# A change to a kernel

A Trainium2 kernel in raw Bass. Each change is traced through the code before it is run; then its result is given, and at the end why.

## The inputs

From the reference program:

~~~python
kernel_name = 'mk_gnn_ffn_d2_gnn_r16_70a71f'
~~~

The reference program's inputs, by name, type and shape:

~~~text
x: float32 [6250, 256]
src: int32 [100000]
dst: int32 [100000]
edge_attr_64: float32 [100000, 64]
L0_gnn_u: float32 [64, 128]
L0_gnn_W1: float32 [448, 512]
L0_gnn_b1: float32 [512]
L0_gnn_W2: float32 [512, 256]
L0_gnn_b2: float32 [256]
L0_ffn_Wr: float32 [256, 8]
L0_ffn_br: float32 [8]
L0_ffn_W1: float32 [8, 256, 512]
L0_ffn_b1: float32 [8, 512]
L0_ffn_W2: float32 [8, 512, 256]
L0_ffn_b2: float32 [8, 256]
L0_ffn_gamma: float32 [256]
L0_ffn_beta: float32 [256]
L1_gnn_W: float32 [256, 256]
L1_ffn_gate_w: float32 [256, 8]
L1_ffn_gate_b: float32 [8]
L1_ffn_w1: float32 [8, 256, 1024]
L1_ffn_b1: float32 [8, 1024]
L1_ffn_w2: float32 [8, 1024, 256]
L1_ffn_b2: float32 [8, 256]
~~~

## The kernel

This version passes the check below. Parts that the changes do not touch are left out, as marked.

~~~python
import concourse.bass as bass
from concourse import mybir
from contextlib import ExitStack
NODES, EDGES, D, DE, DG = 6250, 100000, 256, 64, 128
P = 125
T, ET = NODES // P, EDGES // P
GT = 2
G, N = T // GT, GT * P
EB = 10
B = ET // EB
K = 5
HID0, HID1, HID2 = 512, 512, 1024
E, CAP = 8, 977
SLOTS = 1000
ST = SLOTS // P
HB = B // 2
CB = (4, 12, 8, 8, 8, 20, 12, 8)
CFIRST = tuple(sum(CB[:c]) for c in range(len(CB)))
CLAST = tuple(CFIRST[c] + CB[c] - 1 for c in range(len(CB)))
GA = 14
BR = 128
TB = -(-NODES // BR)
CG = tuple(-(-((EB * P * n + TB * (BR - 1)) // BR) // GA) for n in CB)
GFIRST = tuple(sum(CG[:c]) for c in range(len(CB)))
NGA = sum(CG)
CW = DE + 1
RW = CW + 2
PB = 7
ND = 5
DB = CFIRST[ND]
CAPS = (2, 3, 2, 2, 2)
RANGES = ((288, (0, 1), 0), (352, (2,), 0), (464, (3,), 0), (304, (4,), 0), (304, (4,), 304))
# ... lines 33 to 45 left out
HB0 = 2 * DB
# ... lines 47 to 52 left out
NV = 4
# ... lines 54 to 64 left out
HW = EB // 2
MEAN, RSTD, PROB = range(D, D + 3)
XW = D + 3
# ... lines 68 to 72 left out
class Steps:
    def __init__(self, sem=None):
        self.sem, self.base, self.k = sem, 0, 0
    def up(self):
        self.k += 1
        return 1
    def value(self):
        return self.base + self.k
def in_turns(eng, steps, body, total, head, tail, unit, first=0):
# ... lines 82 to 93 left out
    steps.base, steps.k = start + (total - tail - first - head) * per, 0
# ... lines 95 to 103 left out
def build(nc, a, out):
    f32, f32r, bf16, i32, u32 = mybir.dt.float32, mybir.dt.float32r, mybir.dt.bfloat16, mybir.dt.int32, mybir.dt.uint32
    ALU, ACT, AX = mybir.AluOpType, mybir.ActivationFunctionType, mybir.AxisListType.X
    ctx = ExitStack()
    with ctx:
        def sb(name, shape, dt=f32):
            return ctx.enter_context(nc.sbuf_tensor(name, shape, dt))
# ... lines 111 to 113 left out
        def area(name, shape):
            place[name] = -(-nc.sbuf_base // 32) * 32
# ... lines 116 to 127 stand in the diff
        x_area = area("x", [128, T * D])
        x = x_area[0:P, :].rearrange("p (t d) -> p t d", t=T)
        big = area("big", [128, T * D])
        mid = area("mid", [128, 10240])
        hT = area("hT", [128, 2, 8, N])
# ... lines 133 to 150 stand in the diff
        ones = ones_all[0:P, :]
        iota_f = sb("lo_iota", [128, 2 * P])
        lo_iota = iota_f[0:P, :]
# ... lines 154 to 201 left out
        ps = ctx.enter_context(nc.psum_tensor("ps", [128, 8, 512], f32))
        lo_near, hi_near, one_near = ps[:, 7, 256:256 + BR], ps[0:P, 7, 256 + BR:256 + BR + T], ps[0:P, 7, 256 + BR + T:257 + BR + T]
        def cut(area, rows, at, size):
            return area[0:rows, at:at + size], at + size
        rowb, o = cut(big, P, 0, 2 * EB * P)
        S, o = cut(big, P, o, 2 * EB * P)
        SL, o = cut(big, P, o, EB * P)
        SL = SL.rearrange("p (t q) -> p t q", t=EB)
# ... lines 210 to 216 stand in the diff
        src_lo = hT[0:P, 1, 4:8, :].rearrange("p m n -> p (m n)")[:, 0:ET]
        z = hT[:, 0, 4:8, :].rearrange("p m n -> p (m n)")
        bk_ends, o = cut(ends, P, KEPT, TB + 1)
        bk_cnt, o = cut(ends, P, o, TB)
        sevens, o = cut(ends, TB, o, E)
# ... lines 222 to 226 left out
        place_words, o = cut(ends, 1, o, WP * NGA)
        place_words = place_words.bitcast(i32)
        step_off, o = cut(ends, TB, o, 2)
        dst_i = big[0:P, 9800:9800 + DB * EB].bitcast(i32)
        dst_p = big[0:P, 10200:10200 + DB * EB]
# ... lines 232 to 241 stand in the diff
        node_hot = node_hot.rearrange("p (s t q) -> p s t q", s=2, t=GA)
        ohl, o = cut(big, P, o, CT * P)
        ohh, o = cut(big, P, o, CT * T)
# ... lines 245 to 272 left out
        wB2_hi = over("wB2_hi", "mid", 6144, [128, 8, D])
        xB_hi = over("xB_hi", "mid", 8192, [128, 2, 2, N])
        xB_lo = over("xB_lo", "mid", 9192 + 24, [128, 2, 2, N])
        h0_whole = ends[:, 0:2 * 8 * N].rearrange("p (s m n) -> p s m n", s=2, m=8)
        h0_lo = over("h0_lo", "ends", 0, [128, 2, 8, N])
# ... lines 278 to 290 stand in the diff
        node_sel = node_sel.bitcast(bf16).rearrange("p (s t q) -> p s t q", s=2, t=5)
        dst_rel, o = cut(mid, BR, o, TB * sum(STEP_TILES))
        less_base, o = cut(mid, BR, o, len(RANGES) + 1)
# ... lines 294 to 304 left out
        at_words = at_words.bitcast(i32)
        range_words, o = cut(hT_flat, 1, o, len(RANGES) + 1)
# ... lines 307 to 324 stand in the diff
        g50 = xg[:, :, :, :].rearrange("p s t d -> p (s t d)")[:, 0:16 * T].rearrange("p (k t) -> p k t", k=16)
        prob = row3[:, :, PROB - D]
        acc_gate = wk_area[0:P, 0:2 * T * E].rearrange("p (t c e) -> p t c e", t=T, c=2)
        x_gate = yb[:, :, :, :].rearrange("p s t d -> p (s t d)")[:, 0:T * E]
# ... lines 329 to 335 left out
        in_row, o = cut(ends, P, o, T * E)
        tiles_before, o = cut(ends, P, o, T * E)
        expert_hot, o = cut(ends, P, o, T * E // 2)
        assert o <= KEPT
# ... lines 340 to 357 stand in the diff
        xT_lo = over("xT_lo", "x", 4000, [128, 2, 2, N])
        h_whole = x_area[:, 5000:5000 + 8 * N].rearrange("p (m n) -> p m n", m=8)
        w1_hi = [over("w1_hi0", "x", 7000, [128, 2, HID2]), over("w1_hi1", "big", XE, [128, 2, HID2])]
        w2_hi = [over("w2_hi0", "x", 7000 + 2 * HID2, [128, 8, D]), over("w2_hi1", "big", XE + 2 * HID2, [128, 8, D])]
# ... lines 362 to 364 left out
        nanw = mid[0:P, 8192:8192 + 4 * GT * D].rearrange("p (k t d) -> p k t d", k=4, t=GT)
        x_in = a["x"].rearrange("(t p) d -> p t d", p=P)
        out_v = out.rearrange("(t p) d -> p t d", p=P)
# ... lines 368 to 375 stand in the diff
        x3_v = x3_rows.rearrange("(t p) d -> p t d", p=P)
        s_dve, s_pool = sem("dve_steps"), sem("pool_steps")
# ... lines 378 to 381 left out
        s_col, s_put = sem("low_column_set"), [sem(f"edge_rows_put{k}") for k in range(NV)]
        s_csel, s_cmm = sem("count_onehots_set"), sem("counts_in_psum")
        s_srow, s_hot2, s_a2 = [sem(f"sorted_rows_in{i}") for i in range(NS)], sem("node_onehots_set"), sem("bucket_sums_in_psum")
        s_const = sem("constants_set")
        s_keep, s_kset = sem("sorted_ends_copied"), sem("sorted_ends_placed")
        s_rawT = sem("ends_transposed")
        s_va = [sem(f"edge_attr_in{k}") for k in range(NV)]
# ... lines 389 to 399 left out
        s_kept, s_back, s_xhi, s_xlo, s_hBhi, s_hBlo = sem("ends_kept"), sem("ends_back"), sem("xn_hi"), sem("xn_lo"), sem("ffn0_hidden_hi"), sem("ffn0_hidden_lo")
# ... lines 401 to 406 left out
        s_onto, s_offs, s_gk, s_pair, s_acc = sem("window_select_set"), sem("window_offsets_set"), [sem(f"half_block_gathered{i}") for i in range(4)], sem("window_sums_in_psum"), sem("window_sums_added")
        s_idx = sem("step_indices_set")
# ... lines 409 to 414 left out
        s_hot, s_from = sem("slot_onehots_set"), sem("slot_indices_set")
        s_xe, s_wE = [sem(f"slot_rows_in{i}") for i in range(2)], [sem(f"wE_in{i}") for i in range(2)]
# ... lines 417 to 430 left out
        s_tabs, TABS = s_t1, G
# ... lines 432 to 437 stand in the diff
        s_tp, TP = [s_bA, s_bAset], 1
        QN = E * ST // GT
        QE = ST // GT
# ... lines 441 to 450 left out
        def _(sp):
            steps = Steps()
            def load_ends(c):
                sp.dma_start(src_i[:, CFIRST[c] * EB:(CLAST[c] + 1) * EB], src_in[c]).then_inc(s_src[min(c, 1)], 16)
                if c < ND:
                    sp.dma_start(dst_i[:, CFIRST[c] * EB:(CLAST[c] + 1) * EB], dst_in[c]).then_inc(s_src[min(c, 1)], 16)
            def load_block(b):
                c, k = chunk_of(b), b % NV
                if b >= NV:
                    sp.wait_ge(s_put[k], 16 * EB * (b // NV))
# ... lines 461 to 473 left out
            sp.wait_ge(s_zreg[0], 16 * CG[0])
# ... lines 475 to 480 left out
            sp.dma_start(h_parts[NODES:TB * BR, :], z[0:TB * BR - NODES, 0:2 * D]).then_inc(s_kept, 16)
# ... lines 482 to 494 left out
            sp.wait_ge(s_hxw, 16 * G)
# ... lines 496 to 502 stand in the diff
            in_turns(sp, steps, load_hidden, G, 0, 3, 2, first=2)
            sp.wait_ge(s_kept, 48)
# ... lines 505 to 514 left out
                                 a["L0_ffn_b1"][bass.ds(e, 1)].rearrange("a (c p) -> p (a c)", p=128)).then_inc(s_wB, 16)
                sp.dma_start(b2rows[:, k, :], a["L0_ffn_b2"][bass.ds(e, 1)]).then_inc(s_b2r, 16)
# ... lines 517 to 523 stand in the diff
                    sp.dma_start(hp_v[p, bass.ds(g * GT, GT), :], h_part_r[p, :, :, :].bitcast(f32).rearrange("p t k d -> p t (k d)")).then_inc(s_hw[1], 16)
            in_turns(sp, steps, store_h, G, 2, 3, 2)
            sp.dma_start(tab_in, tab_kept).then_inc(s_back, 16)
            sp.dma_start(kept_dst, sorted_ends[:, 1, :]).then_inc(s_back, 16)
            sp.dma_start(kept_lo, sorted_ends[:, 0, :]).then_inc(s_back, 16)
            for k in range(2):
                sp.wait_ge(s_hw[k], PW * G)
            def load_h(r, h, q, i, slot):
                if not (isinstance(i, int) and q + 12 * i < 3):
                    sp.wait_ge(s_prod, PROD + q + 12 * i - 2)
                sp.dma_start(h_in_r[:, slot].bitcast(f32).rearrange("p k d -> p (k d)"), h_parts.rearrange("(b p) d -> b p d", p=BR)[bass.ds(h, 1)].rearrange("a p d -> p (a d)")).then_inc(s_hin[slot], 16)
# ... lines 535 to 584 left out
            with nc.allow_non_contiguous_dma(reason="three columns of the experts' rows"):
                for p in ROW_PARTS:
                    sp.dma_start(x3_v[p, :, D:XW], row3[p]).then_inc(s_prob, 16)
            for i in range(2):
                sp.wait_ge(s_rows[i], PW * ((G + 1 - i) // 2))
            for k in range(OUT_COPIES):
                n = slice(k * NODES // OUT_COPIES, (k + 1) * NODES // OUT_COPIES)
                sp.dma_start(out[n, :], x3_rows[n, 0:D]).then_inc(s_base, 16)
# ... lines 593 to 599 left out
                sp.wait_ge(s_sc[s], 16 * GT * QN // 2)
            sp.wait_ge(s_base, 16 * OUT_COPIES)
# ... lines 602 to 607 stand in the diff
                act.dma_start(sorted_z[0][:, j * GA * RW:(j + 1) * GA * RW], z[:, 0:GA * RW]).then_inc(s_zreg[ZSEM[0]], 16)
            def low_column(b):
                c, k, n = chunk_of(b), b % NV, slice(b * EB, (b + 1) * EB)
                if b == CFIRST[c]:
                    act.wait_ge(s_pos, c + 1)
                if b >= NV:
                    act.wait_ge(s_put[k], 16 * EB * (b // NV))
# ... lines 615 to 621 stand in the diff
                act.dma_start(sorted_z[1][:, j * GA * RW:(j + 1) * GA * RW], z[:, 0:GA * RW]).then_inc(s_zreg[ZSEM[1]], 16)
            def row(name):
# ... lines 624 to 787 left out
            for k in range(2):
                h = slice(k * HID1, (k + 1) * HID1)
                act.activation(wB1_hi[:, :, h], wB1[:, :, h], ACT.Copy).then_inc(s_wBhi, 1)
            x_hi(0, 0)
            for k in range(2):
                h = slice(4 * k, 4 * k + 4)
                act.activation(wB2_hi[:, h, :], wB2[:, h, :], ACT.Copy, scale=wcol[:, k:k + 1]).then_inc(s_wBhi, 1)
# ... lines 795 to 800 left out
                h_copy(g, g % 2)
# ... lines 802 to 808 stand in the diff
                for i in range(HW):
                    i_ = act.activation(onto[:, slot, i, :], lo_iota[:, 0:WN], ACT.Abs, bias=not_dst[:, bass.ds((HB0 + hb) * HW + i, 1)])
                i_.then_inc(s_offs, 1)
                act.wait_ge(s_offs, hb + 1)
                act.activation(onto[:, slot], onto[:, slot], ACT.Relu, bias=1.0, scale=-1.0).then_inc(s_onto, 1)
            def adjacency_copy(r, q, i):
# ... lines 815 to 818 left out
                act.activation(adj[:, s, 0:w], ps[:, 2 + s, 0:w], ACT.Copy).then_inc(s_adje, 1)
# ... lines 820 to 830 left out
            def copy_turn(r, i):
                for m in range(4):
# ... lines 833 to 840 left out
                    hb = r * 16 + i * 4 + m + 2
# ... lines 842 to 853 left out
            def msg_copy(b, s=None):
# ... lines 855 to 859 left out
                act.activation(ms[:, s].rearrange("p (h t) d -> p h (t d)", h=5), ps[0:P, 0:5, :], ACT.Copy).then_inc(s_mcp, 1)
            def acc_gate_copy(g, s=None):
                s = g % 2 if s is None else s
                act.wait_ge(s_accT, ACCT + g + 1)
                act.activation(acc_gate[:, bass.ds(g * GT, GT)], ps[0:P, 2 * s:2 * s + 2, 0:2 * IW].rearrange("p t (c n) -> p t c n", c=2)[:, :, :, 128:IW], ACT.Copy).then_inc(s_l3, 1)
            def gate_copy(g, s=None):
                s = g % 2 if s is None else s
# ... lines 867 to 873 stand in the diff
                act.wait_ge(s_accT, ACCT + 1)
                act.activation(gate_sum, ps[0:P, 5, 0:E], ACT.Copy)
                in_turns(act, Steps(), acc_gate_copy, G, 2, 1, 2)
            with act.Else():
# ... lines 878 to 885 left out
                act.activation(gate_sum, ps[0:P, 5, 0:E], ACT.Copy).then_inc(s_t3e, 1)
            act.wait_ge(s_gate, 1)
            act.activation(gate[:, 3, :], gate[:, 1, :], ACT.Exp).then_inc(s_e1x, 1)
            for c in range(T // EB):
# ... lines 890 to 892 left out
                act.activation(token_parts[:, c % 2, :, 1, :], hi_hot[:, c % 2], ACT.Copy, scale=one_up).then_inc(s_tp[0], 1)
            def split_weights(e, es, k):
                act.activation(weight_piece(k, w1_hi[es], w2_hi[es]), weight_piece(k, w1E[:, es], w2E[:, es]), ACT.Copy).then_inc(s_whi, 1)
# ... lines 896 to 938 left out
        def _(pool):
            steps = Steps()
            nc.gpsimd.memset(ident[:, :], 0.0).then_inc(s_pool, steps.up())
            nc.gpsimd.memset(not_first[:, :], 0.0).then_inc(s_pool, steps.up())
            nc.gpsimd.memset(before[:, :], 0.0).then_inc(s_pool, steps.up())
            nc.gpsimd.memset(ones_all[:, :], 1.0).then_inc(s_pool, steps.up())
            nc.gpsimd.memset(neg_half[:, :], -0.5).then_inc(s_pool, steps.up())
            for k in range(NV):
                nc.gpsimd.memset(va[k][:, :, DE:CW], 1.0).then_inc(s_pool, steps.up())
            nc.gpsimd.iota(iota_i[:, :], [[1, 2 * P]], base=0, channel_multiplier=0).then_inc(s_pool, steps.up())
            pool.wait_ge(s_pool, steps.value())
            nc.gpsimd.affine_select(out=ident[:, :], in_=ident[:, :], compare_op=ALU.not_equal, fill=1.0, base=0,
                                    pattern=[[-1, 128]], channel_multiplier=1).then_inc(s_pool, steps.up())
            nc.gpsimd.affine_select(out=before[:, :], in_=before[:, :], compare_op=ALU.is_ge, fill=1.0, base=0,
                                    pattern=[[-1, P]], channel_multiplier=1).then_inc(s_pool, steps.up())
            nc.gpsimd.affine_select(out=not_first[:, :], in_=not_first[:, :], compare_op=ALU.is_ge, fill=1.0, base=0,
                                    pattern=[[1, P]], channel_multiplier=-1).then_inc(s_pool, steps.up())
            nc.gpsimd.tensor_copy(iota_f[:, :], iota_i[:, :]).then_inc(s_pool, steps.up())
            nc.gpsimd.tensor_copy(hi_iota[:, :], iota_i[0:P, 0:T]).then_inc(s_pool, steps.up())
            nc.gpsimd.tensor_copy(e_iota[:, :], iota_i[0:P, 0:E]).then_inc(s_pool, steps.up())
            pool.wait_ge(s_pool, steps.value())
            nc.gpsimd.iota(iota_i[:, 0:T], [[P, T]], base=0, channel_multiplier=1).then_inc(s_pool, steps.up())
# ... lines 961 to 972 stand in the diff
                        put_rows(i * NV + k, k, c)
# ... lines 974 to 979 stand in the diff
                    for k in range(NV):
                        put_rows(CFIRST[c] + k, k, c)
                elif CFIRST[c] < ROOT_AT <= CLAST[c]:
                    put_blocks(c, CFIRST[c], ROOT_AT)
# ... lines 984 to 988 left out
            nc.gpsimd.tensor_tensor(dis[:, :], deg[:, :], neg_half[:, :], ALU.pow).then_inc(s_pool, steps.up())
            pool.wait_ge(s_pool, steps.value())
# ... lines 991 to 1000 left out
            def h_lo_part(g):
                pool.wait_ge(s_hrow, g + 1)
                nc.gpsimd.tensor_tensor(h_part_r[:, :, 1], h_row, h_part_r[:, :, 0].bitcast(f32), ALU.subtract).then_inc(s_hplo, 1)
# ... lines 1004 to 1023 left out
            def gather_in_order(hb, s=None):
                s = hb % 4 if s is None else s
                pool.wait_ge(s_idx, hb + 1)
                if not (isinstance(hb, int) and hb < 4):
# ... lines 1028 to 1034 stand in the diff
                    pool.wait_ge(s_mmm, b - 1)
                pool.nop(nofuse=True)
                for i in range(EB):
                    nc.gpsimd.indirect_dma_start(mg[:, s, i, :], None, h_rows, bass.IndirectOffsetOnAxis(idx_a[:, s, i:i + 1], 0)).then_inc(s_gk[2 * s + i // HW], 16)
# ... lines 1039 to 1057 left out
                def settle():
                    pool.wait_ge(s_pool, steps.value())
# ... lines 1060 to 1086 left out
            for c in range(T // EB):
# ... lines 1088 to 1090 left out
                nc.gpsimd.tensor_tensor(token_parts[:, c % 2, :, 0, :], hi_hot[:, c % 2],
                                        hi_iota[:, c * EB:(c + 1) * EB].unsqueeze(2).to_broadcast([P, EB, E * ST]), ALU.mult).then_inc(s_tp[1], 1)
            def hidden_lo(q, s):
                if not (isinstance(q, int) and q < 2):
                    pool.wait_ge(s_o5, q - 1)
                for i in range(4):
                    m = slice(2 * i, 2 * i + 2)
                    pool.wait_ge(s_hhi, q * 4 + (i + 1))
                    nc.gpsimd.tensor_tensor(h_lo[:, s, m, :], h_whole[:, m, :], h_hi[:, s, m, :].bitcast(f32), ALU.subtract).then_inc(s_hlo, 1)
            def scatter_results(q, es, j):
# ... lines 1101 to 1111 stand in the diff
                for j in range(QE):
                    q, s = e * QE + j, j % 2
# ... lines 1114 to 1128 left out
            for j in range(QE):
                if j >= 2:
                    pool.wait_ge(s_xe[j % 2], 16 * GT)
# ... lines 1132 to 1138 left out
        def _(dve):
# ... lines 1140 to 1142 left out
            def settle(c=st):
                dve.wait_ge(c.sem, c.value())
# ... lines 1145 to 1163 left out
            def positions(c):
# ... lines 1165 to 1200 left out
                v.scalar_tensor_tensor(rest, full, -float(BR), total, ALU.mult, ALU.add).then_inc(s_dve, st.up())
# ... lines 1202 to 1204 left out
                v.tensor_scalar(rows, tiles, float(BR), None, ALU.mult).then_inc(s_hist, 1)
                dve.wait_ge(s_histp, 3 * c + 2)
                base = ps[0:P, 5, 64:64 + TB]
                v.scalar_tensor_tensor(base, ps[0:P, 5, 0:TB], -1.0 - FAR, bk_ends[:, 0:TB], ALU.add, ALU.subtract).then_inc(s_dve, st.up())
                v.tensor_copy(starts, ps[0:TB, 4, 8:9]).then_inc(s_dve, st.up())
                settle()
# ... lines 1211 to 1216 stand in the diff
                settle()
# ... lines 1218 to 1221 left out
                v.scalar_tensor_tensor(pos[:, cols], tile_, -float(BR), pos[:, cols], ALU.mult, ALU.add).then_inc(s_dve, st.up())
                settle()
                v.scalar_tensor_tensor(pos[:, cols], pos[:, cols], float(nt), tile_, ALU.mult, ALU.add).then_inc(s_pos, 1)
                dve.wait_ge(s_histp, 3 * c + 3)
                dve.wait_ge(s_pos, c + 1)
                if c < ND:
                    v.tensor_copy(btab[:, c * TB:(c + 1) * TB], ps[:, 4, 64:64 + TB]).then_inc(s_dve, st.up())
                    v.tensor_scalar(btab[:, (ND + c) * TB:(ND + c + 1) * TB], ps[:, 4, 128:128 + TB], float(GFIRST[c] * GA), None, ALU.add).then_inc(s_dve, st.up())
                    v.tensor_scalar(first_words[:, c * TB:(c + 1) * TB], ps[0:1, 4, 128:128 + TB], float(GFIRST[c] * GA), None, ALU.add).then_inc(s_dve, st.up())
# ... lines 1231 to 1236 left out
            dve.wait_ge(s_const, 1)
            v.tensor_scalar(sevens, e_iota[0:TB, :], float(PB), n_iota[0:TB, 0:1], ALU.mult, ALU.is_equal).then_inc(s_dve, st.up())
# ... lines 1239 to 1244 left out
            v.tensor_scalar(step_off[:, 0:1], step_off[:, 0:1], 512.0 - PB * CW, float(CW), ALU.mult, ALU.add).then_inc(s_dve, st.up())
# ... lines 1246 to 1265 left out
            for c in range(4, len(CB)):
# ... lines 1267 to 1272 stand in the diff
            settle()
            high_low(hi, lo, dst_f[:, :], hl_i, hl_w)
            for c in range(ND):
                b_ = EB * CFIRST[FIRST_OF[c]]
                v.tensor_scalar(windows[:, 2 * CFIRST[c]:2 * (CLAST[c] + 1)], dst_f[0:1, b_:b_ + 1].to_broadcast([1, 2 * CB[c]]),
                                float(NB - SPAN[c]), None, ALU.min).then_inc(s_dve, st.up())
            v.tensor_copy(windows[:, HB0:2 * B], dst_f[0:1, HB0 * HW:ET].rearrange("a (b k) -> a b k", k=HW)[:, :, 0:1].rearrange("a b k -> a (b k)")).then_inc(s_sch, 1)
            v.tensor_scalar(bk_ge[0:1, 0:ND * TB], btab[0:1, 0:ND * TB], float(min(CAPS)), None, ALU.is_gt).then_inc(s_dve, st.up())
            settle()
            v.tensor_scalar(bk_ge[0:1, TB:2 * TB], btab[0:1, TB:2 * TB], float(CAPS[1]), None, ALU.is_gt).then_inc(s_dve, st.up())
# ... lines 1283 to 1285 left out
            for c in range(ND):
                v.tensor_copy(btab[:, 2 * ND * TB + c:2 * ND * TB + c + 1], ps[:, 3, 2 * CFIRST[c]:2 * CFIRST[c] + 1]).then_inc(s_dve, st.up())
            v.tensor_tensor(not_dst.rearrange("p (b k) -> p b k", k=HW), ps[0:P, 3, 0:2 * B].unsqueeze(2).to_broadcast([P, 2 * B, HW]),
                            dst_f.rearrange("p (b k) -> p b k", k=HW), ALU.subtract).then_inc(s_dve, st.up())
# ... lines 1290 to 1292 left out
            for first, last, span in [(CFIRST[c], CLAST[c] + 1, SPAN[c]) for c in range(ND)] + [(DB, B, WN)]:
                n = slice(first * EB, last * EB)
                v.scalar_tensor_tensor(hits[1][:, n], not_dst[:, n], -float(span), hits[0][:, n], ALU.is_gt, ALU.mult).then_inc(s_dve, st.up())
# ... lines 1296 to 1537 left out
            def select_turn(r, i):
                for m in range(4):
                    for k in range(3 * m, 3 * m + 3):
                        select_edges(r, i * 12 + k + 1, r * TB + k + 1, i)
                    hb = r * 16 + i * 4 + m - 1
# ... lines 1543 to 1546 left out
            def in_order_sums():
# ... lines 1548 to 1553 left out
                for r, (w, chunks, off) in enumerate(RANGES):
                    base = tab_in[:, 2 * ND * TB + chunks[0]:2 * ND * TB + chunks[0] + 1]
# ... lines 1556 to 1605 left out
            def msg_select(b, s, turn):
# ... lines 1607 to 1613 left out
                v.tensor_copy(idx_a[:, s, :], src_f[:, bass.ds(b * EB, EB)]).then_inc(c.sem, c.up())
                v.tensor_tensor(S[:, s], rowb[:, s], col.unsqueeze(2).to_broadcast([P, EB, P]), ALU.is_equal).then_inc(c.sem, c.up())
                settle(c)
                rows_to_add(s, col, idx_b[:, s, :], s_dsel, c)
            def sum_tables(g, s, turn):
                c = unsorted
                dve.wait_ge(s_drow[s], turn * (16 * K) + 16 * (B // 2))
                for k in range(1, K):
                    o_ = acc[:, bass.ds(g * GT, GT), :] if k == K - 1 else yb[:, s]
                    v.tensor_tensor(o_, tab[:, s, 0] if k == 1 else yb[:, s], tab[:, s, k], ALU.add).then_inc(
# ... lines 1624 to 1626 left out
            def gate_constants(c):
                v.memset(in_row, 1.0).then_inc(c.sem, c.up())
                v.memset(tiles_before, 0.0).then_inc(c.sem, c.up())
# ... lines 1630 to 1636 stand in the diff
                settle(c)
                v.memset(in_row.rearrange("p (e t) -> p e t", e=E)[:, :, 0:1], 0.0).then_inc(c.sem, c.up())
            def gate_logits(first, c):
                n, k = slice(first, T), T - first
# ... lines 1641 to 1648 left out
                v.tensor_tensor(m, row3[:, n, 0:1].to_broadcast([P, k, E]), gate_sum.unsqueeze(1).to_broadcast([P, k, E]), ALU.mult).then_inc(c.sem, c.up())
# ... lines 1650 to 1654 left out
                step(l, l, gb[:, :].unsqueeze(1).to_broadcast([P, k, E]), ALU.add)
            dve.wait_ge(s_dis, 1)
# ... lines 1657 to 1663 stand in the diff
                for g in range(G):
                    add_sums(g, g % 2)
# ... lines 1666 to 1713 left out
            v.tensor_reduce(g50[:, 1, :], gate3[:, 3], AX, ALU.add).then_inc(s_dve, st.up())
            red(g50[:, 2, :], gate3[:, 3], ALU.max)
            v.reciprocal(g50[:, 3, :], g50[:, 1, :]).then_inc(s_dve, st.up())
            settle()
            v.tensor_tensor(prob, g50[:, 2, :], g50[:, 3, :], ALU.mult).then_inc(s_gate, 1)
# ... lines 1719 to 1728 left out
            v.scalar_tensor_tensor(g50[:, 10, :], g50[:, 7, :], -float(P), g50[:, 5, :], ALU.mult, ALU.add).then_inc(s_dve, st.up())
            tt(g50[:, 9, :], g50[:, 9, :], g50[:, 7, :], ALU.add)
            v.scalar_tensor_tensor(g50[:, 11, :], g50[:, 5, :], float(CAP), g50[:, 9, :], ALU.is_lt, ALU.mult).then_inc(s_gate, 1)
            dve.wait_ge(s_gate, 4)
            settle()
            for c in range(T // EB):
                s, n = c % 2, slice(c * EB, (c + 1) * EB)
                if c >= 2:
# ... lines 1737 to 1748 stand in the diff
            ts(slot_none, slot_token, 0.0, float(NODES + 1), ALU.is_equal, ALU.mult)
            v.scalar_tensor_tensor(slot_to, slot_token, -1.0, slot_none, ALU.add, ALU.add).then_inc(s_dve, st.up())
# ... lines 1751 to 1820 left out
        def _(pe):
# ... lines 1822 to 2043 left out
            def products(r, q, i, first=False, last=False):
                w, s, slot = RANGES[r][0], q % 2, q % 3
# ... lines 2046 to 2136 left out
            for c in range(T // EB):
                pe.wait_ge(s_hot, c + 1)
# ... lines 2139 to 2145 stand in the diff
                pe.wait_ge(s_xn, q + 1)
                if not (isinstance(q, int) and q < 2):
# ... lines 2148 to 2213 left out
~~~

## The check

Each version is built for the chip and then run in the instruction-level simulator with its race detector on. The run must end, and the outputs must be finite and agree with the reference within bounds. A version can fail by a data race, a semaphore race, a deadlock, NaN or inf, wrong values, a read of memory that it has not written, or a refusal by the build. The simulator fills memory that was never written with NaN and refuses most reads of bytes that still belong to an earlier tile.

## Change 1, to the kernel above

~~~diff
--- before.py
+++ after.py
@@ -116,12 +116,12 @@
             return sb(name, shape)
         def dram(name, rows, cols):
             return nc.dram_tensor(name, (rows, cols), f32, kind="Internal").ap()
-        sorted_rows = [dram(f"sorted{c}", CG[c] * GA * BR, RW) for c in range(len(CB))]
+        sorted_rows = [dram(f"sorted{c}", CG[c] * GA * BR + (128 - P) * EB * CB[c], RW) for c in range(len(CB))]
         node_sum = [dram(f"node_sum{k}", NODES + P, D) for k in range(K)]
         hid_x = nc.dram_tensor("hid_x", (G, 128, 4 * N), f32, kind="Internal").ap()
         h_rows = dram("h_rows", NODES, D)
         h_parts = dram("h_parts", TB * BR, 2 * D)
-        ends_kept = dram("ends_kept", P, 3 * ET)
+        ends_kept = dram("ends_kept", 128, 3 * ET)
         tab_kept = dram("tab_kept", BR, 2 * ND * TB + ND)
         sorted_ends = nc.dram_tensor("sorted_ends", (BR, 2, KS), f32, kind="Internal").ap()
         x3_rows = dram("x3_rows", NODES, XW)
@@ -133,18 +133,20 @@
         xg_area = area("xg", [P, 2 * GT * D])
         xg = xg_area[:, :].rearrange("p (s t d) -> p s t d", s=2, t=GT)
         inv = sb("inv", [BR, TB])
-        xh = sb("xh", [P, 2, GT, D])
+        xh_all = sb("xh", [128, 2, GT, D])
+        xh = xh_all[0:P, :, :, :]
         xTg = area("xTg", [128, 2, 2, N])
-        yb = sb("yb", [P, 2, GT, D])
-        wk_area = sb("wk", [P, 2 * GT * D])
-        wk = wk_area[:, :].rearrange("p (s t d) -> p s t d", s=2, t=GT)
+        yb_all = sb("yb", [128, 2, GT, D])
+        yb = yb_all[0:P, :, :, :]
+        wk_area = sb("wk", [128, 2 * GT * D])
+        wk = wk_area[0:P, :].rearrange("p (s t d) -> p s t d", s=2, t=GT)
         ends = area("ends", [128, 2 * 8 * N])
         KEPT = 3 * ET
-        src_f, dst_f = ends[0:P, 0:ET], ends[0:P, ET:2 * ET]
+        src_all, src_f, dst_f = ends[:, 0:ET], ends[0:P, 0:ET], ends[0:P, ET:2 * ET]
         not_dst = ends[0:P, 2 * ET:KEPT]
         aT = ends[0:DE, KEPT:KEPT + 2 * N].rearrange("p (s n) -> p s n", s=2)
-        idx_a = sb("idx_a", [P, 2, EB], u32)
-        idx_b = sb("idx_b", [P, 2, EB], u32)
+        idx_all = [sb("idx_a", [128, 2, EB], u32), sb("idx_b", [128, 2, EB], u32)]
+        idx_a, idx_b = (i[0:P, :, :] for i in idx_all)
         ident = sb("ident", [128, 128])
         before = sb("before", [P, P])
         ones_all = sb("ones", [128, P])
@@ -210,7 +212,9 @@
         rowb = rowb.bitcast(i32).rearrange("p (s t q) -> p s t q", s=2, t=EB)
         S = S.rearrange("p (s t q) -> p s t q", s=2, t=EB)
         bk_count = big[0:P, 0:EB * max(CB) * TB]
-        pos = big[0:P, 12000:12000 + ET]
+        pos_all = big[:, 12000:12000 + ET]
+        pos = pos_all[0:P, :]
+        spare_rows = x_area[:, 0:ET].bitcast(i32)
         bk_hot = mid[0:P, 0:EB * max(CB) * TB // 2].bitcast(bf16)
         src_i = xTg[0:P, :, :, :].rearrange("p a c n -> p (a c n)")[:, 0:ET].bitcast(i32)
         src_hi = big[0:P, 11000:11000 + EB * max(CB)]
@@ -232,10 +236,11 @@
         btab = big[:, 11200:11200 + 2 * ND * TB + ND]
         first_words = big[0:1, 11700:11700 + ND * TB].bitcast(i32)
         assert o <= 2 * 8 * N
-        va = [area_.rearrange("p (t d) -> p t d", t=EB) for area_ in (
-            yb[:, :, :, :].rearrange("p s t d -> p (s t d)")[:, 0:EB * RW], wk_area[0:P, 0:EB * RW],
-            xh[:, :, :, :].rearrange("p s t d -> p (s t d)")[:, 0:EB * RW], mid[0:P, 9386:9386 + EB * RW])]
-        to_row = [idx_a[:, 0, :], idx_a[:, 1, :], idx_b[:, 0, :], idx_b[:, 1, :]]
+        va_all = [area_.rearrange("p (t d) -> p t d", t=EB) for area_ in (
+            yb_all[:, :, :, :].rearrange("p s t d -> p (s t d)")[:, 0:EB * RW], wk_area[:, 0:EB * RW],
+            xh_all[:, :, :, :].rearrange("p s t d -> p (s t d)")[:, 0:EB * RW], mid[:, 9386:9386 + EB * RW])]
+        va = [v_[0:P, :, :] for v_ in va_all]
+        to_row = [idx_all[k // 2][:, k % 2, :] for k in range(NV)]
         rows2, o = cut(big, BR, 0, NS * GA * RW)
         node_hot, _ = cut(big, BR, o, 2 * GA * BR)
         rows2 = rows2.rearrange("p (s t d) -> p s t d", s=NS, t=GA)
@@ -278,13 +283,14 @@
         h_hi = over("h_hi", "hT", 0, [128, 2, 8, N])
         wrow = wk[0:1, 0].rearrange("a t d -> a (t d)")[:, 0:2 * P].rearrange("a (k p) -> a k p", k=2)
         b2rows = wk[0:1, 1]
-        h_row = wk_area[:, GT * D:2 * GT * D].rearrange("p (t d) -> p t d", t=GT)
+        h_row = wk_area[0:P, GT * D:2 * GT * D].rearrange("p (t d) -> p t d", t=GT)
         h_part_r = over("h_part_r", "xg", 0, [P, GT, 2, D])
         mg = mid[0:P, 0:2 * EB * D].rearrange("p (s t d) -> p s t d", s=2, t=EB)
         ms = mid[0:P, 2 * EB * D:4 * EB * D].rearrange("p (s t d) -> p s t d", s=2, t=EB)
         acc = big[0:P, 0:T * D].rearrange("p (t d) -> p t d", t=T)
         accT = big[:, 0:2 * NB].rearrange("p (c n) -> p c n", c=2)
-        mg4 = mid[0:P, 0:4 * HW * D].rearrange("p (s t d) -> p s t d", s=4, t=HW)
+        mg4_all = mid[:, 0:4 * HW * D].rearrange("p (s t d) -> p s t d", s=4, t=HW)
+        mg4 = mg4_all[0:P, :, :, :]
         onto = mid[0:P, 5120:5120 + 4 * HW * WN].rearrange("p (s t q) -> p s t q", s=4, t=HW)
         adj = over("adj", "mid", 7040, [128, 2, 512])
         node_sel, o = cut(mid, BR, 8064, 2 * 5 * BR // 2)
@@ -307,18 +313,18 @@
         range_words = range_words.bitcast(i32)
         assert o <= 4000
         kept_lo = xTg[:, :, :, :].rearrange("p a c n -> p (a c n)")[:, 0:KS]
-        idx4 = idx_a[:, :, :].rearrange("p s (j k) -> p (s j) k", j=2)
+        idx4 = idx_all[0][:, :, :].rearrange("p s (j k) -> p (s j) k", j=2)
         tab_in = ends[:, 2800:2800 + 2 * ND * TB + ND]
         near = ps[:, 6, 0:500]
         tab = mid[0:P, 0:2 * K * GT * D].rearrange("p (s k t d) -> p s k t d", s=2, k=K, t=GT)
         row3 = xg_area[:, 16 * T:(16 + XW - D) * T].rearrange("p (t c) -> p t c", t=T)
-        lo_hot, o = cut(big, P, 0, EB * P)
+        lo_hot, o = cut(big, P, 0, EB * 128)
         hi_hot, o = cut(big, P, o, EB * E * ST)
         token_parts, o = cut(big, P, o, 2 * EB * E * ST)
         lo_hot = lo_hot.bitcast(bf16).rearrange("p (s t q) -> p s t q", s=2, t=EB)
         hi_hot = hi_hot.bitcast(bf16).rearrange("p (s t q) -> p s t q", s=2, t=EB)
         token_parts = token_parts.bitcast(bf16).rearrange("p (s t k q) -> p s t k q", s=2, t=EB, k=2)
-        slot_token, slot_none, slot_from, slot_to = (wk_area[0:P, k * E * ST:(k + 1) * E * ST] for k in range(4))
+        slot_token, slot_none, slot_from, slot_to = (wk_area[:, k * E * ST:(k + 1) * E * ST] for k in range(4))
         slot_from, slot_to = slot_from.bitcast(u32), slot_to.bitcast(u32)
         gate = big[0:P, 8240:8240 + 10 * T * E].rearrange("p (k q) -> p k q", k=10)
         gate3 = gate.rearrange("p k (t e) -> p k t e", t=T)
@@ -340,18 +346,19 @@
         before_b, o = cut(ends, P, 3300, (P + 1) // 2)
         ones_b, o = cut(ends, P, o, (P + 1) // 2)
         hi_keys, o = cut(ends, P, o, E * ST // 2)
-        lo_keys, o = cut(ends, P, o, (P + 1) // 2)
+        lo_keys, o = cut(ends, P, o, 128 // 2)
         left, o = cut(ends, P, o, E)
         one_up, o = cut(ends, P, o, 1)
         expert_hot = expert_hot.bitcast(bf16)
         before_b, ones_b = before_b.bitcast(bf16)[:, 0:P], ones_b.bitcast(bf16)[:, 0:P]
-        hi_keys, lo_keys = hi_keys.bitcast(bf16), lo_keys.bitcast(bf16)[:, 0:P]
+        hi_keys, lo_keys = hi_keys.bitcast(bf16), lo_keys.bitcast(bf16)
         logit3, sum3, mean3, hot3 = (r.rearrange("p (t e) -> p t e", t=T) for r in (logit, sum_part, mean_part, expert_hot))
-        from_idx = idx_a[:, :, 0:ST]
-        out_idx = idx_b[:, :, 0:ST]
+        from_idx = idx_all[0][:, :, 0:ST]
+        out_idx = idx_all[1][:, :, 0:ST]
         XE = -(-2 * ST * XW // 8) * 8
         assert XE + 2 * HID2 + 8 * D <= 8240
-        xe = big[0:P, 0:2 * ST * XW].rearrange("p (s t d) -> p s t d", s=2, t=ST)
+        xe_all = big[:, 0:2 * ST * XW].rearrange("p (s t d) -> p s t d", s=2, t=ST)
+        xe = xe_all[0:P, :, :, :]
         w1E = mid[:, 0:2 * 2 * HID2].rearrange("p (s c f) -> p s c f", s=2, c=2)
         w2E = mid[:, 4096:4096 + 2 * 8 * D].rearrange("p (s c d) -> p s c d", s=2, c=8)
         h_lo = over("h_lo", "x", 0, [128, 2, 8, N])
@@ -368,8 +375,8 @@
         attr = [a["edge_attr_64"][CFIRST[c] * EB * P:(CLAST[c] + 1) * EB * P, :].rearrange("(p i) d -> p i d", p=P) for c in range(len(CB))]
         src_in = [a["src"][CFIRST[c] * EB * P:(CLAST[c] + 1) * EB * P].rearrange("(p i) -> p i", p=P) for c in range(len(CB))]
         dst_in = [a["dst"][CFIRST[c] * EB * P:(CLAST[c] + 1) * EB * P].rearrange("(p i) -> p i", p=P) for c in range(ND)]
-        sorted_v = [t.rearrange("(p t) d -> p t d", p=BR) for t in sorted_rows]
-        sorted_z = [t.rearrange("(p t) d -> p (t d)", p=BR) for t in sorted_rows]
+        sorted_v = [t[0:CG[c] * GA * BR, :].rearrange("(p t) d -> p t d", p=BR) for c, t in enumerate(sorted_rows)]
+        sorted_z = [t[0:CG[c] * GA * BR, :].rearrange("(p t) d -> p (t d)", p=BR) for c, t in enumerate(sorted_rows)]
         h_v = h_rows.rearrange("(t p) d -> p t d", p=P)
         hp_v = h_parts[0:NODES, :].rearrange("(t p) d -> p t d", p=P)
         ns_v = [t[0:NODES, :].rearrange("(t p) d -> p t d", p=P) for t in node_sum]
@@ -432,6 +439,7 @@
         s_lnb, LNB = s_v0, 1
         s_z, Z1 = s_csel, G
         s_yr, YR = s_hist, 3 * len(CB)
+        s_spare, BACK = s_back, 16 * NV
         s_m3, M3 = s_pos, len(CB)
         s_gl, GL = s_words, len(CB)
         s_col64, COL64 = s_deg, 1
@@ -496,7 +504,7 @@
             load_hidden(0)
             load_hidden(1)
             sp.wait_ge(s_sched, 1)
-            sp.dma_start(ends_kept, ends[0:P, 0:KEPT]).then_inc(s_kept, 16)
+            sp.dma_start(ends_kept, ends[:, 0:KEPT]).then_inc(s_kept, 16)
             sp.dma_start(tab_kept, btab).then_inc(s_kept, 16)
             sp.wait_ge(s_kset, ND * TB)
             sp.dma_start(sorted_ends, kept).then_inc(s_endk, 16)
@@ -517,7 +525,7 @@
             def store_h(g, s=None):
                 if isinstance(g, int) and g == G - 2:
                     sp.wait_ge(s_oB, G)
-                    sp.dma_start(ends[0:P, 0:KEPT], ends_kept).then_inc(s_back, 16)
+                    sp.dma_start(ends[:, 0:KEPT], ends_kept).then_inc(s_back, 16)
                 sp.wait_ge(s_hplo, HPLO + g + 1)
                 for p in ROW_PARTS:
                     sp.dma_start(h_v[p, bass.ds(g * GT, GT), :], h_row[p]).then_inc(s_hw[0], 16)
@@ -602,6 +610,9 @@
         @block.scalar
         def _(act):
             steps = Steps()
+            for k in range(NV):
+                act.dma_start(va_all[k][P:128, :, :], a["edge_attr_64"][0:32, :].rearrange("r d -> (r d)")[0:(128 - P) * EB * RW]
+                              .rearrange("(p t d) -> p t d", p=128 - P, t=EB)).then_inc(s_spare, 16)
             act.wait_ge(s_start, 1)
             act.wait_ge(s_va[0], 16)
             for j in range(CG[0]):
@@ -615,7 +626,8 @@
                 act.activation(va[k][:, :, CW:CW + 1], src_lo[:, n].unsqueeze(2), ACT.Copy)
                 if b < DB:
                     act.activation(va[k][:, :, CW + 1:RW], dst_p[:, n].unsqueeze(2), ACT.Copy)
-                act.activation(to_row[k], pos[:, n], ACT.Copy).then_inc(s_col, 1)
+                act.activation(to_row[k], pos_all[:, n], ACT.Copy).then_inc(s_col, 1)
+            act.wait_ge(s_const, 2)
             for b in range(NV):
                 low_column(b)
             for j in range(ZHALF, CG[1]):
@@ -802,7 +814,7 @@
             def sources(hb, slot, gathers):
                 if not (isinstance(hb, int) and hb < 4):
                     act.wait_ge(s_gk[slot], gathers * (16 * HW))
-                act.activation(idx4[:, slot, :], src_f[:, bass.ds((HB0 + hb) * HW, HW)], ACT.Copy).then_inc(s_idx, 1)
+                act.activation(idx4[:, slot, :], src_all[:, bass.ds((HB0 + hb) * HW, HW)], ACT.Copy).then_inc(s_idx, 1)
             def select_nodes(hb, slot):
                 if not (isinstance(hb, int) and hb < 4):
                     act.wait_ge(s_pair, hb - 3)
@@ -867,7 +879,7 @@
                 act.wait_ge(s_t3, g + 1)
                 act.activation(xTg[:, s], ps[:, 2 + s, 0:2 * N].rearrange("p (c n) -> p c n", c=2), ACT.Copy).then_inc(s_t3e, 1)
             act.wait_ge(s_sched, 1)
-            act.wait_ge(s_back, 64)
+            act.wait_ge(s_back, BACK + 64)
             with act.If_eq(act.to_reg(act.value_load(in_order[0:1, 0:1], min_val=0, max_val=1)), 1):
                 act.activation(x_now, x[:, 0, :], ACT.Copy).then_inc(s_t3e, 1)
                 in_order_copies()
@@ -961,12 +973,18 @@
             pool.wait_ge(s_pool, steps.value())
             nc.gpsimd.tensor_copy(n_iota[:, :], iota_i[0:P, 0:T]).then_inc(s_pool, steps.up())
             nc.gpsimd.tensor_scalar(spare[:, :], iota_i[0:P, 0:1], float(NODES), None, ALU.add).then_inc(s_const, 1)
+            nc.gpsimd.iota(spare_rows, [[128 - P, ET]], base=-P, channel_multiplier=1).then_inc(s_pool, steps.up())
+            pool.wait_ge(s_pool, steps.value())
+            for c in range(len(CB)):
+                n = slice(CFIRST[c] * EB, (CLAST[c] + 1) * EB)
+                i_ = nc.gpsimd.tensor_scalar(pos_all[:, n], spare_rows[:, n], float(CG[c] * GA * BR - (128 - P) * EB * CFIRST[c]), None, ALU.add)
+            i_.then_inc(s_const, 1)
             def put_rows(b, k, c):
                 pool.wait_ge(s_va[k], b * 4 + (16 - 4 * k))
                 pool.wait_ge(s_col, b + 1)
                 pool.nop(nofuse=True)
                 for i in range(EB):
-                    nc.gpsimd.indirect_dma_start(sorted_rows[c], bass.IndirectOffsetOnAxis(to_row[k][:, i:i + 1], 0), va[k][:, i, :], None).then_inc(s_put[k], 16)
+                    nc.gpsimd.indirect_dma_start(sorted_rows[c], bass.IndirectOffsetOnAxis(to_row[k][:, i:i + 1], 0), va_all[k][:, i, :], None).then_inc(s_put[k], 16)
             def put_blocks(c, first, last):
                 with pool.Fori(first // NV, last // NV) as i:
                     for k in range(NV):
@@ -974,6 +992,7 @@
             def root(ready, done, n, out_, in_):
                 pool.wait_ge(ready, n)
                 nc.gpsimd.tensor_tensor(out_, in_, neg_half[:, 0:in_.shape[1]], ALU.pow).then_inc(done, 1)
+            pool.wait_ge(s_spare, 16 * NV)
             for c in range(len(CB)):
                 pool.wait_ge(s_zreg[ZSEM[c]], 16 * sum(CG[k] for k in range(len(CB)) if ZSEM[k] == ZSEM[c]))
                 if CB[c] == NV:
@@ -1028,7 +1047,7 @@
                     pool.wait_ge(s_pair, hb - 3)
                 pool.nop(nofuse=True)
                 for i in range(HW):
-                    nc.gpsimd.indirect_dma_start(mg4[:, s, i, :], None, h_rows, bass.IndirectOffsetOnAxis(idx4[:, s, i:i + 1], 0)).then_inc(s_gk[s], 16)
+                    nc.gpsimd.indirect_dma_start(mg4_all[:, s, i, :], None, h_rows, bass.IndirectOffsetOnAxis(idx4[:, s, i:i + 1], 0)).then_inc(s_gk[s], 16)
             def gather(b, s):
                 pool.wait_ge(s_dsel, b + 1)
                 if not (isinstance(b, int) and b < 2):
@@ -1101,11 +1120,11 @@
                 pool.wait_ge(s_y5, q + 1)
                 pool.nop(nofuse=True)
                 for t in range(GT):
-                    nc.gpsimd.indirect_dma_start(out, bass.IndirectOffsetOnAxis(out_idx[:, es, GT * j + t:GT * j + t + 1], 0), yb[:, j % 2, t, :],
+                    nc.gpsimd.indirect_dma_start(out, bass.IndirectOffsetOnAxis(out_idx[:, es, GT * j + t:GT * j + t + 1], 0), yb_all[:, j % 2, t, :],
                                                  None, bounds_check=NODES - 1, oob_is_err=False).then_inc(s_sc[j % 2], 16)
             def gather_rows(es, j):
                 for t in range(GT * j, GT * (j + 1)):
-                    nc.gpsimd.indirect_dma_start(xe[:, es, t, :], None, x3_rows, bass.IndirectOffsetOnAxis(from_idx[:, es, t:t + 1], 0)).then_inc(s_xe[j % 2], 16)
+                    nc.gpsimd.indirect_dma_start(xe_all[:, es, t, :], None, x3_rows, bass.IndirectOffsetOnAxis(from_idx[:, es, t:t + 1], 0)).then_inc(s_xe[j % 2], 16)
             def expert(e, es=None):
                 fixed = isinstance(e, int)
                 es = e % 2 if es is None else es
@@ -1211,6 +1230,8 @@
                 v.tensor_scalar(bk_ge[:, 0:min(nt, 2 * P)], lo_iota[0:TB, 0:min(nt, 2 * P)], starts, None, ALU.is_ge).then_inc(s_hist, 1)
                 v.tensor_tensor(count, count, base.unsqueeze(2).to_broadcast([P, TB, n]), ALU.add).then_inc(s_dve, st.up())
                 settle()
+                if c == 0:
+                    dve.wait_ge(s_const, 2)
                 v.tensor_reduce(pos[:, cols], bk_count[:, 0:TB * n].rearrange("p (h i) -> p i h", h=TB), AX, ALU.max).then_inc(s_dve, st.up())
                 settle()
                 v.tensor_copy(part, pos[:, cols]).then_inc(s_dve, st.up())
@@ -1267,6 +1288,8 @@
                 positions(c)
             dve.wait_ge(s_raw, 32)
             v.tensor_copy(raw_f, raw_i).then_inc(s_start, 1)
+            v.memset(ends[96:128, 0:KEPT], 0.0).then_inc(s_dve, st.up())
+            settle()
             dve.wait_ge(s_rawT, 1)
             for k, f in enumerate((src_f, dst_f)):
                 v.tensor_copy(f[:, :].rearrange("p (h c t) -> p h (c t)", h=2, c=4), ps[0:P, 2 * k:2 * k + 2, 0:400]).then_inc(s_dve, st.up())
@@ -1630,7 +1653,7 @@
                 v.tensor_copy(before_b, before[:, :]).then_inc(c.sem, c.up())
                 v.tensor_copy(ones_b, ones).then_inc(c.sem, c.up())
                 v.tensor_copy(hi_keys, lo_iota[:, 1:1 + E * ST]).then_inc(c.sem, c.up())
-                v.tensor_scalar(lo_keys, lo_iota[:, 0:P], -float(P), None, ALU.add).then_inc(c.sem, c.up())
+                v.tensor_scalar(lo_keys, lo_iota[:, 0:128], -float(P), None, ALU.add).then_inc(c.sem, c.up())
                 v.tensor_scalar(left, e_iota[:, :], -1.0, float(E), ALU.mult, ALU.add).then_inc(c.sem, c.up())
                 v.tensor_scalar(one_up, n_iota[:, 0:1], 1.0, None, ALU.add).then_inc(c.sem, c.up())
                 v.tensor_scalar(tile_end, e_iota[:, :], float(P), None, ALU.mult).then_inc(c.sem, c.up())
@@ -1657,7 +1680,7 @@
             dve.wait_ge(s_xlo, G)
             v.memset(big[:, 0:2 * NB], 0.0).then_inc(s_dve, st.up())
             settle()
-            dve.wait_ge(s_back, 64)
+            dve.wait_ge(s_back, BACK + 64)
             with dve.If_eq(dve.to_reg(dve.value_load(in_order[0:1, 0:1], min_val=0, max_val=1)), 1):
                 in_order_sums()
                 gate_constants(sorted_)
@@ -1737,12 +1760,12 @@
                     dve.wait_ge(s_grk, c)
                 v.tensor_tensor(hi_hot[:, s], hi_keys.unsqueeze(1).to_broadcast([P, EB, E * ST]),
                                 g50[:, 11, n].unsqueeze(2).to_broadcast([P, EB, E * ST]), ALU.is_equal).then_inc(s_col64, 1)
-                v.tensor_tensor(lo_hot[:, s], lo_keys.unsqueeze(1).to_broadcast([P, EB, P]),
-                                g50[:, 10, n].unsqueeze(2).to_broadcast([P, EB, P]), ALU.is_equal).then_inc(s_hot, 1)
+                v.tensor_tensor(lo_hot[:, s], lo_keys.unsqueeze(1).to_broadcast([P, EB, 128]),
+                                g50[:, 10, n].unsqueeze(2).to_broadcast([P, EB, 128]), ALU.is_equal).then_inc(s_hot, 1)
             dve.wait_ge(s_grk, T // EB + 1)
-            v.tensor_copy(slot_none, ps[0:P, 4, E * ST:2 * E * ST]).then_inc(s_dve, st.up())
-            settle()
-            v.scalar_tensor_tensor(slot_token, ps[0:P, 4, 0:E * ST], float(P), slot_none, ALU.mult, ALU.add).then_inc(s_dve, st.up())
+            v.tensor_copy(slot_none, ps[:, 4, E * ST:2 * E * ST]).then_inc(s_dve, st.up())
+            settle()
+            v.scalar_tensor_tensor(slot_token, ps[:, 4, 0:E * ST], float(P), slot_none, ALU.mult, ALU.add).then_inc(s_dve, st.up())
             settle()
             ts(slot_from, slot_token, -1.0, 0.0, ALU.add, ALU.max)
             v.tensor_copy(from_idx[:, 0, :], slot_from[:, 0:ST]).then_inc(s_from, 1)
@@ -2139,7 +2162,7 @@
                 for k in range(2):
                     pe.wait_ge(s_tp[k], TP + c + 1)
                 for i in range(EB):
-                    i_ = mm(ps[0:P, 4, 0:2 * E * ST], lo_hot[:, c % 2, i, :], token_parts[:, c % 2, i, :, :].rearrange("p k q -> p (k q)"),
+                    i_ = mm(ps[:, 4, 0:2 * E * ST], lo_hot[:, c % 2, i, :], token_parts[:, c % 2, i, :, :].rearrange("p k q -> p (k q)"),
                             start=(c == 0 and i == 0), stop=(c == T // EB - 1 and i == EB - 1))
                 i_.then_inc(s_grk, 1)
             def T5(q, s):
~~~

### Trace

1. The hunks, in order.
 - DRAM: `sorted_rows[c]` gains `(128 - P) * EB * CB[c]` rows; `ends_kept` becomes 128 rows.
 - SBUF: `xh`, `yb`, `wk`, `idx_a` and `idx_b` are allocated on 128 partitions, with `[0:P]` views; `src_all` is added.
 - Views: `pos_all`, `spare_rows` (on `x_area`), `va_all`, 128-row `to_row`, `mg4_all`, `idx4`, `xe_all`, `from_idx`, `out_idx`, `slot_*`; `lo_hot` and `lo_keys` widen to 128 columns.
 - `sorted_v` and `sorted_z` are cut to the old row count.
 - `s_spare` aliases `s_back`, with `BACK = 64`.
 - SP: `ends` is saved and restored on 128 partitions.
 - ACT: four DMAs fill `va_all[k][P:128]`; there is a wait on `s_const` 2, 128-row index copies, and `s_back` at `BACK + 64`.
 - Pool: iota and eight adds into `pos_all`, a `s_spare` wait, 128-row indirect DMAs.
 - DVE: a `s_const` 2 wait, a memset of `ends[96:128, 0:KEPT]`, wider one-hots and slot arithmetic.
 - PE: 128-row output in bank 4.

2. Spare row numbers. The iota gives `3*j - 125 + p`. At p=125 and j=0 this is 0; at p=127 and j=799 it is 2399. The add is `CG[c]*1792 - 3*10*CFIRST[c]`. For c=0, columns 0..39 give offsets 0..119 past the old end, and 3*10*4=120 rows were added. For c=1, CFIRST=4, column 40 gives 120-120=0 and column 159 gives at most 479-120=359, against 360 rows. For c=7, CFIRST=72, j=799 gives 2399-2160=239 against 240. All stay in bounds and are distinct. The zeroing and reading views stop at the old end, so these rows feed nothing.

3. Is `pos_all` ordered between Pool and its other users? Pool writes all 128 rows, the last add raising `s_const` to 2. The seven earlier adds raise nothing, but they cover disjoint columns, and each Q7 core takes the instructions in turn. DVE waits for `s_const` 2 before its first `tensor_reduce(pos...)`; ACT waits for 2 before `low_column(0)`. The older `s_const` 1 wait needs only the earlier increment. Pool waits on nothing from DVE between start and these adds, so no cycle forms. `big` columns 12000..12799 lie above `first_words`, which ends at 11945.

4. Is `spare_rows` safe in `x_area[:, 0:800]`? The iota is followed by `pool.wait_ge(s_pool, steps.value())` before the adds read it. The lines that load `x` are left out, so its order against this scratch cannot be settled. No printed line touches it that early.

5. Are `va_all` rows 125..127 written before a put reads them? Each source is 3*670=2010 of 2048 elements. Destinations are disjoint from the `[0:P]` loads and from the memset of ones. `pool.wait_ge(s_spare, 16 * NV)` is 64, the whole count of four DMAs, ahead of all puts. The Trainium skill's DMA page says only the full count means landed, and 64 is full for all four.

6. Can SP's later `s_back` increments meet that 64? SP's first comes in `store_h(G-2)`, after the earlier `s_hplo` waits; Pool raises those in `h_lo_part`, whose definition stands after the put loop and which works on later data. So Pool's wait is behind by then. The printed final waits ask 128 = 64 + four loads (`ends`, `tab_in`, `kept_dst`, `kept_lo`). The counts agree.

7. `ends`: the memset starts at partition 96 over 32 partitions and columns 0..2399. It also clears rows 96..124 of `src_f`, `dst_f` and `not_dst`. Are these lost? The copies into `src_f` and `dst_f` follow after `settle()`, and `not_dst` is written later still. `bk_ends` begins at column 2400, outside it. `s_sched` precedes the save, and the restore still waits for `s_oB`. Rows 125..127 of `src_all` come back as 0, so `sources` gives index 0 and the gathers read `h_rows[0]`, a valid row behind the same waits as before. `mg4` readers keep 0:P.

8. Slots. `lo_keys` now runs -125..2. `g50[:, 10]` is position - 125*`g50[:, 7]`, and `hi_keys` starts at 1, so the high part is one-based and a kept token's low part is in -125..-1. Keys 0..2 match no kept token; a dropped one has high 0 and an all-zero `hi_hot`. The matmul has K=125, M=128, N=128, in one bank. Rows 125..127 sum to 0: `slot_from` is max(-1, 0)=0, and `slot_to` is -1+6251=6250. The bound is 6249 with `oob_is_err=False`, so those rows are skipped. `slot_*` take 256 `wk_area` columns, on matching 128-row operands.

9. Sizes. `lo_hot` 1280 + `hi_hot` 640 + `token_parts` 1280 = 3200, below `gate` at 8240. The keys from 3300 end at 3300+63+63+32+64+8+1=3531, past `tab_in`'s end at 3295. `xe_all` covers 4144 columns; rows 125..127 there were last `accT`, and the gathers follow `s_from`, after `s_grk`.

10. The scatter: `yb_all[:, j % 2, t, :]` reads 128 rows. Who wrote rows 125..127? The spare DMA covers flat columns 0..669 only. For j even, columns 0..511 are covered. For j odd, t=0 is 512..767, of which 670..767 is unwritten, and t=1 is 768..1023, all unwritten. The printed results use `yb`, now `[0:P]`. So NaN sits in source rows of the scatter. Does it travel? All three rows carry index 6250, out of bounds, and are skipped, so no NaN reaches `out`. Whether the source view itself counts as an unwritten read when its row is discarded is not settled by the printed lines; the Trainium skill does not say.

11. Weighing. Row numbers, counts, bounds and order close. The riskiest new access is the odd-j scatter from rows 125..127 of `yb_all`; it is closed for data by `bounds_check=NODES - 1, oob_is_err=False` together with index 6250. Hazard G remains possible there, and the unseen `x` load is a lesser doubt. The forecast is a pass, held with moderate confidence.

Verdict before the run: it passes the check (chance of passing: 60 in 100).

### Result

The version read memory that it had not written, or went out of bounds.

~~~text
RuntimeError: Attempt to read data for sbuf tensor yb (id: 14) accessed memory that's partially uninitialized
~~~

## Trying a fix

Step 10 already found it: the message's `yb` (id 14) is the odd-j scatter source, whose rows 125..127 lack columns 670..1023. Skipped indices do not excuse the read. A repair must write those bytes before Pool's scatters; a fifth DMA, counted in `BACK`, touches no other row.

~~~diff
--- before.py
+++ after.py
@@ -440,5 +440,5 @@
         s_z, Z1 = s_csel, G
         s_yr, YR = s_hist, 3 * len(CB)
-        s_spare, BACK = s_back, 16 * NV
+        s_spare, BACK = s_back, 16 * (NV + 1)
         s_m3, M3 = s_pos, len(CB)
         s_gl, GL = s_words, len(CB)
@@ -614,4 +614,7 @@
                 act.dma_start(va_all[k][P:128, :, :], a["edge_attr_64"][0:32, :].rearrange("r d -> (r d)")[0:(128 - P) * EB * RW]
                               .rearrange("(p t d) -> p t d", p=128 - P, t=EB)).then_inc(s_spare, 16)
+            act.dma_start(yb_all[P:128, :, :, :].rearrange("p s t d -> p (s t d)")[:, EB * RW:2 * GT * D],
+                          a["edge_attr_64"][0:32, :].rearrange("r d -> (r d)")[0:(128 - P) * (2 * GT * D - EB * RW)]
+                          .rearrange("(p d) -> p d", p=128 - P)).then_inc(s_spare, 16)
             act.wait_ge(s_start, 1)
             act.wait_ge(s_va[0], 16)
@@ -993,5 +996,5 @@
                 pool.wait_ge(ready, n)
                 nc.gpsimd.tensor_tensor(out_, in_, neg_half[:, 0:in_.shape[1]], ALU.pow).then_inc(done, 1)
-            pool.wait_ge(s_spare, 16 * NV)
+            pool.wait_ge(s_spare, BACK)
             for c in range(len(CB)):
                 pool.wait_ge(s_zreg[ZSEM[c]], 16 * sum(CG[k] for k in range(len(CB)) if ZSEM[k] == ZSEM[c]))
~~~

The fifth DMA writes the missing 354 columns of three rows from 1062 finite elements, and Pool waits for all five DMAs, count 80, before any put or scatter. The ACT and DVE waits follow `BACK` to 144, which is 80 plus four loads. The risks are a left-out wait on `s_back` with a plain count, or a later fault in the values that this stop hid. Both look small. Chance of passing: 84 in 100.

The patched version passed the check.

The run confirms that writing columns 670..1023 of partitions 125..127 removes the refusal, and that the totals 80 and 144 agree with the waits. The patch only quiets the check: by the code the rows that it fills are dropped by the scatter, so the results are the same without it. It gives up no part of the change; it adds one transfer, for which Pool also waits before the first put. Widening the first of the four fills to all 1024 columns is another place to mend; it needs 3*1024 = 3072 elements, so 48 rows of `edge_attr_64` in place of 32. The bytes need not be written, as the text before the run has it: a scatter with source and index cut back to `[0:P]` would not read them either, but that takes back this part of the change. The patched version was not run on a chip.

## Why change 1 failed

The rule that decides the case comes from the stated check, which the message bears out: a source read is judged on its bytes, whatever becomes of the row. Before the change `yb` had P = 125 partitions and the scatter read only those, so no spare partition was in its source. By the code the spare rows carry index 6250 with `bounds_check=NODES - 1, oob_is_err=False`, so they should be dropped.

On a chip. Only the checker objects to this; by the code and the pages no harm to the result on a chip follows (not run).

The trace in hindsight. Step 10 reached the exact place and its arithmetic is right. It went wrong by asking only whether NaN travels to `out`, then leaving open "Whether the source view itself counts as an unwritten read". The check's own wording closes that: it makes no exception for a row later discarded. Step 11 is right that `bounds_check` and index 6250 close the case for the data in `out`; its error is to forecast a pass over this scatter's read of unwritten source bytes, which the check refuses here although the rows are dropped.

Step 5 was correct for the puts, which read only columns 0..669 there, but the fill was sized for that reader alone.

The counts in steps 2, 8 and 9 hold on recount, and so does the total of step 6 for four fills; the patched version raises it by 16 on both sides. The doubt of step 4 about `x_area` rests on left-out lines; the patched version keeps that scratch and passes the simulator.

To carry over. When a transfer is widened to spare partitions, compare the columns initialised there with those read by every view of that buffer, not only the view the fill was written for. An out-of-bounds destination index does not excuse an unwritten source under this check.
